# A change to a kernel

A Trainium2 kernel in raw Bass. Each change is traced through the code before it is run; then its result is given, and at the end why.

## The inputs

The reference program's inputs, by name, type and shape:

~~~text
x: float32 [6250, 256]
src: int32 [100000]
dst: int32 [100000]
edge_weight: float32 [100000]
L0_gnn_eps: float32 [1]
L0_gnn_W1: float32 [256, 256]
L0_gnn_b1: float32 [256]
L0_gnn_g1: float32 [256]
L0_gnn_be1: float32 [256]
L0_gnn_W2: float32 [256, 256]
L0_gnn_b2: float32 [256]
L0_gnn_g2: float32 [256]
L0_gnn_be2: float32 [256]
L0_ffn_Wr: float32 [256, 8]
L0_ffn_br: float32 [8]
L0_ffn_ln_g: float32 [8, 256]
L0_ffn_ln_b: float32 [8, 256]
L0_ffn_W1: float32 [8, 256, 1024]
L0_ffn_b1: float32 [8, 1024]
L0_ffn_W2: float32 [8, 1024, 256]
L0_ffn_b2: float32 [8, 256]
L1_gnn_c1_w1: float32 [256, 256]
L1_gnn_c1_b1: float32 [256]
L1_gnn_c1_w2: float32 [256, 256]
L1_gnn_c1_b2: float32 [256]
L1_gnn_c1_g: float32 [256]
L1_gnn_c1_b: float32 [256]
L1_gnn_bn1_g: float32 [256]
L1_gnn_bn1_b: float32 [256]
L1_gnn_c2_w1: float32 [256, 256]
L1_gnn_c2_b1: float32 [256]
L1_gnn_c2_w2: float32 [256, 256]
L1_gnn_c2_b2: float32 [256]
L1_gnn_c2_g: float32 [256]
L1_gnn_c2_b: float32 [256]
L1_gnn_bn2_g: float32 [256]
L1_gnn_bn2_b: float32 [256]
L1_ffn_sW1: float32 [256, 256]
L1_ffn_sb1: float32 [256]
L1_ffn_sW2: float32 [256, 128]
L1_ffn_sb2: float32 [128]
L1_ffn_sW3: float32 [128, 256]
L1_ffn_sb3: float32 [256]
L1_ffn_eW1: float32 [4, 256, 128]
L1_ffn_eb1: float32 [4, 128]
L1_ffn_eW2: float32 [4, 128, 64]
L1_ffn_eb2: float32 [4, 64]
L1_ffn_eW3: float32 [4, 64, 256]
L1_ffn_eb3: float32 [4, 256]
L1_ffn_gW: float32 [256, 4]
L1_ffn_gb: float32 [4]
~~~

## The kernel

This version passes the check below. Parts that the changes do not touch are left out, as marked.

~~~python
from contextlib import ExitStack
import numpy as np
import concourse.bass as bass
from concourse import mybir
F32 = mybir.dt.float32
I32 = mybir.dt.int32
I16 = mybir.dt.int16
BF16 = mybir.dt.bfloat16
ALU = mybir.AluOpType
ACT = mybir.ActivationFunctionType
AX = mybir.AxisListType
P = 128
N = 6250
D = 256
KD = D // P
NB = 50
FULL = N // P
REST = N - FULL * P
BLK = 2 * P
NJ = NB // 2
LAST = N - (NJ - 1) * BLK
EDGES = 100000
SRC, DST, WEIGHT = range(3)
EPT = 784
G = 4
NG = EPT // G
GE = G * P
GR = NG // 2
RING = 7
LEAD = 3
UN = 6
LR = RG = 3
COPIES = 3
MSG = LR * G * D
X_PART = 16
PROW = 6 * 2 * GE + 17 * D
SUM_ROWS = NB * P + P
ZERO = 17 * D
EPS = 1e-5
E8, H = 8, 1024
KH = H // P
TOK = 256
MT = (2 * N - E8) // TOK + E8
SPARE = P
TOKEN_ROWS = NB * P
WIDE_ROW = D + 2
COLS = MT * TOK // P
SLOTS_FFN = 4
STEPS_MIN = -(-2 * N // (TOK * SLOTS_FFN))
BIG = 1e4
CLAMPED = "node numbers are clamped to 0..N-1 before the ranges are made"
ROUNDED = "the first round is 0 or NQ"
NQ = 11
NA = NQ * RING
HALF = -(-NA // 2)
SIDE = 3
KG = 2 * HALF
KC = KG * G
STREAMS = ((0, 2), (1, 7))
TOP = max(t0 + w for t0, w in STREAMS)
MID = 19200
REC = 2 * P + 2
HALVES = 2 * HALF
ZS, ZW = KG // SIDE - 1, ((1, 512), (4, 448))
FEED = {"summed_product": (0, 2), "norm_product": (2, 8), "norm_to_rows": (8, 14), "router": (14, 23),
        "expert_ffn": (23, 72), "combine_message": (72, HALVES)}
FEED_STEPS = 11
def take(eng, sem, n=1):
    eng.wait_ge(sem, n)
    eng.sem_inc(sem, -n)
def chain(eng, ins, sem):
    ins.then_inc(sem, 1)
    take(eng, sem)
class Chip:
    pass
def stage(nc, fn, name):
    with ExitStack() as ctx:
        tag, used = f"{name}{nc.next_id()}", []
        def sb(what, shape, dt=F32):
            return ctx.enter_context(nc.sbuf_tensor(f"{tag}_{what}", shape, dt))
        def sem(what):
            used.append(nc.alloc_semaphore(f"{tag}_{what}"))
            return used[-1]
        with nc.Block(no_gpsimd_drain=True) as block:
            fn(block, sb, sem)
        nc.clear_and_free_semaphores(used)
        nc.all_engine_barrier()
def flat(t):
    return t[:].rearrange("p a b -> p (a b)")
def carve(area, start, shape):
    size = int(np.prod(shape))
    v = area[:, start:start + size]
    if len(shape) == 2:
        v = v.rearrange("p (a b) -> p a b", b=shape[1])
    if len(shape) == 3:
        v = v.rearrange("p (a b c) -> p a b c", b=shape[1], c=shape[2])
    return v
def tile_at(t, i):
    return t[:, bass.ds(i, 1), :].rearrange("p a d -> p (a d)")
LIST_BANKS = 6
def pair_rows(c, s):
    t0, w = STREAMS[s]
    return c.pair_dram[s][0:NB * P * w, :].rearrange("(p n) d -> p (n d)", p=P)
class Feed:
    def __init__(self, sem, slots):
        self.slots = slots
        self.rec_in = [sem(f"rec_in{r}") for r in range(len(slots))]
        self.rec_free = [sem(f"rec_free{r}") for r in range(len(slots))]
        self.landed = [sem(f"pair_landed{s}") for s in range(2)]
        self.clear = sem("pair_clear")
def feed_slots(area, at, n):
    return [carve(area, at + r * 2 * REC, (2, REC)) for r in range(n)]
def load_record(eng, c, f, n, r):
    records = c.rec_dram.rearrange("(s u) h p w -> p s (u h) w", s=2)
    eng.dma_start(f.slots[r], records[:, :, bass.ds(n, 1), :].rearrange("p s a w -> p s (a w)")).then_inc(f.rec_in[r], 16)
def add_pairs(pool, c, f, n, r, k, before):
# ... lines 117 to 124 left out
    goal = f.slots[r][:, s, 2 * P:REC].bitcast(I32)
    pool.indirect_dma_start(c.pair_dram[s], bass.IndirectOffsetOnAxis(ap=goal[:, j:j + 1], axis=0),
                            f.slots[r][:, s, j * P:(j + 1) * P], None, compute_op=ALU.add).then_inc(f.landed[s], 16)
# ... lines 128 to 130 left out
def feed_all(pool, c, f, count):
    R = len(f.slots)
# ... lines 133 to 136 left out
def prepare(nc, c, a):
    def run(block, sb, sem):
        af = flat(c.A)
        names = ("src", "dst", "edge_weight")
        order = (DST, SRC, WEIGHT)
        size = 2 * GE
        raw = [af[0:GR, i * size:(i + 1) * size] for i in range(3)]
        raw = [raw[0].bitcast(I32), raw[1].bitcast(I32), raw[2]]
# ... lines 145 to 147 left out
        hi_i = af[:, 2 * EPT:3 * EPT].bitcast(I32)
        by_lane = lambda t: t.rearrange("r (h j p) -> r h j p", h=2, j=G)
        by_edge = lambda t: t.rearrange("r (h p j) -> r h j p", h=2, j=G)
        range_f, range_i = sb("range_f", [GR, 2, 2]), sb("range_i", [GR, 2, 2], I32)
# ... lines 152 to 158 left out
        def load_x(eng, lo, hi, part):
            eng.dma_start(c.X[:, lo:hi, :], a["x"][lo * P:hi * P, :].rearrange("(t p) d -> p t d", p=P)).then_inc(c.x_in[part], 16)
# ... lines 161 to 200 left out
        def _(pool):
# ... lines 202 to 205 left out
            pool.iota(spare[:], pattern=[[0, 1]], base=NB * P, channel_multiplier=1,
                      allow_small_or_imprecise_dtypes=True).then_inc(spare_made, 1)
            pool.wait_ge(made, 3)
            pool.affine_select(out=c.ident[:], in_=c.ident[:], compare_op=ALU.not_equal, fill=1.0,
                               base=0, pattern=[[-1, P]], channel_multiplier=1).then_inc(consts, 1)
            pool.affine_select(out=c.upper[:], in_=c.upper[:], compare_op=ALU.is_gt, fill=0.0,
                               base=0, pattern=[[1, P]], channel_multiplier=-1).then_inc(consts, 1)
            pool.iota(c.iota[:], pattern=[[1, P]], base=0, channel_multiplier=0,
                      allow_small_or_imprecise_dtypes=True).then_inc(consts, 1)
            pool.iota(c.node[:], pattern=[[P, NB]], base=0, channel_multiplier=1,
                      allow_small_or_imprecise_dtypes=True).then_inc(consts, 1)
            pool.iota(c.first[:], pattern=[[P, NB]], base=0, channel_multiplier=0,
# ... lines 218 to 221 left out
            for lo, hi in ((0, 96), (96, REST)):
                pool.dma_start(c.X[lo:hi, FULL, :], a["x"][FULL * P + lo:FULL * P + hi, :]).then_inc(c.x_in[3], 16)
# ... lines 224 to 238 left out
        def _(dve):
# ... lines 240 to 243 left out
            dve.memset(c.X[:, FULL:NB, :], 0.0).then_inc(v, 1)
# ... lines 245 to 255 left out
            dve.tensor_reduce(range_f[:, :, 0], keys, AX.X, ALU.min).then_inc(v, 1)
            dve.tensor_reduce(range_f[:, :, 1], keys, AX.X, ALU.max).then_inc(v, 1)
            take(dve, v, 2)
            chain(dve, ts(range_f[:], range_f[:], 0.0, float(N - 1), ALU.max, ALU.min), v)
            chain(dve, ts(range_f[:, :, 1], range_f[:, :, 1], float(P), None, ALU.add), v)
# ... lines 261 to 279 left out
            row_of, other = c.row_of, c.other
# ... lines 281 to 284 left out
            ts(row_of, c.edges[:, SRC, :], float(NB), None, ALU.mult).then_inc(v, 1)
            take(dve, v, 3)
            chain(dve, ts(hi_i, hi_i, P.bit_length() - 1, None, ALU.logical_shift_right), v)
            chain(dve, dve.scalar_tensor_tensor(row_of, hi_i, float(1 - P * NB), row_of, ALU.mult, ALU.add), v)
            dve.wait_ge(spare_made, 1)
            ts(other, row_of, -1.0, spare[:, 0:1], ALU.mult, ALU.add).then_inc(v, 1)
            dve.wait_ge(range_spread, 1)
            dve.tensor_copy(c.dst_ranges[:], c.ps[6][:, 0:NG * 2]).then_inc(v, 1)
            ts(first_node[:], first, float(P), None, ALU.mult).then_inc(v, 1)
# ... lines 294 to 296 left out
def load_w(eng, c, slot, w_dram):
    eng.dma_start(c.w[slot][:], w_dram.rearrange("(k p) n -> p k n", p=P)).then_inc(c.w_in[slot], 16)
# ... lines 299 to 302 left out
def scattered_sum(nc, c, a):
# ... lines 304 to 306 left out
    def run(block, sb, sem):
# ... lines 308 to 310 left out
        same = [carve(tf, at + h * GE, (G, P)) for h in range(LR)]
# ... lines 312 to 317 left out
        goal, idx = sb("goal", [P, LR, G]), sb("idx", [P, LR, G], I32)
# ... lines 319 to 331 left out
        x_rows, x_cols, seven = sb("x_rows", [P, 2, D]), sb("x_cols", [P, 2 * KD, P]), c.ps[7]
# ... lines 333 to 354 left out
        first_tile, tile_i, tile_f = sb("first_tile", [P, KG]), sb("tile_i", [P, KC], I32), sb("tile_f", [P, KC])
# ... lines 356 to 368 left out
        def centre(act, tiles):
            for t in tiles:
                act.activation(c.X[:, t, :], c.X[:, t, :], ACT.Identity, bias=minus_mean[:, t:t + 1]).then_inc(centred, 1)
# ... lines 372 to 378 left out
        def in_order(eng, ahead_of, now, after=lambda n: None, beside=lambda i, h: None, side=lambda i, h: None):
# ... lines 380 to 405 left out
        def _(sp):
            def lane(i, h):
# ... lines 408 to 420 left out
            for h in range(LR, UN):
                lane(0, h)
            for h in range(LR):
                lane(1, h)
# ... lines 425 to 430 left out
            for h in range(LR, UN):
                lane(1, h)
# ... lines 433 to 435 left out
            with sp.Fori(2, ZS + 2) as i:
                for h in range(UN):
                    lane(i, h)
# ... lines 439 to 444 left out
            with sp.Fori(ZS + 2, LOOPS) as i:
                for h in range(UN):
                    lane(i, h)
            for h in range(TAIL):
                lane(LOOPS, h)
# ... lines 450 to 456 left out
        def _(pool):
# ... lines 458 to 487 left out
            for n in range(2):
                tiles, rows = first_rows[n]
                for t in tiles:
                    ins = pool.tensor_scalar(rows[:, (t - tiles[0]) * D:(t - tiles[0] + 1) * D], c.X[:, t, :], grown[:, t:t + 1], None, ALU.mult)
# ... lines 492 to 503 left out
        def _(act):
# ... lines 505 to 530 left out
            def x_beside(i, h):
                if h == 0:
                    act.copy(x_rows[:], c.X[:, bass.ds(i * 2, 2), :]).then_inc(x_rows_ready, 1)
# ... lines 534 to 539 left out
            def side_beside(i, h):
# ... lines 541 to 545 left out
                act.copy(record[r][:, :, 2 * P:REC].bitcast(I32), goal_key[:, r, :].rearrange("p (h j) -> p h j", h=2))
# ... lines 547 to 561 left out
            def first_sum(n):
                tiles, rows = first_rows[n]
                for t in tiles:
                    ins = act.activation(rows[:, (t - tiles[0]) * D:(t - tiles[0] + 1) * D], c.X[:, t, :], ACT.Copy, scale=grown[:, t:t + 1])
# ... lines 566 to 591 left out
        def _(pe):
# ... lines 593 to 598 left out
            def rows_of(b, s, p, first):
                take(pe, coef_ready[p])
                for j in range(G):
                    mm = pe.matmul(out[s][j // 2][:, j % 2 * D:(j % 2 + 1) * D], coef[p][:, j * P:(j + 1) * P], tile_at(c.X, b),
# ... lines 603 to 659 left out
        def _(dve):
            tt, ts = dve.tensor_tensor, dve.tensor_scalar
            def lane_firsts(i, h):
                g, r = i * UN + h, h % LR
                lane = lanes_of(c, h)
                dve.wait_ge(c.lane_in[h], i * 16 + 16)
                take(dve, same_free[r])
                for j in range(G):
                    ins = dve.scalar_tensor_tensor(same[r][:, j, :], lane[:, j * P:(j + 1) * P], c.edges[:, SRC, bass.ds(g * G + j, 1)],
# ... lines 669 to 671 left out
                chain(dve, dve.tensor_reduce(seen[:], same[r], AX.X, ALU.add), v)
                chain(dve, dve.scalar_tensor_tensor(moved[:], seen[:], 1.5, c.other[:, bass.ds(g * G, G)], ALU.is_gt, ALU.mult), v)
                tt(goal[:, r, :], moved[:], c.row_of[:, bass.ds(g * G, G)], ALU.add).then_inc(goal_ready[r], 1)
            def pick(g, s, key):
                for j in range(G):
                    ins = ts(picks[s][:, j, :], c.iota[:], key(j), c.edges[:, WEIGHT, bass.ds(g * G + j, 1)], ALU.is_equal, ALU.mult)
# ... lines 678 to 694 left out
            def keys_first():
# ... lines 696 to 698 left out
                chain(dve, dve.scalar_tensor_tensor(by_group(absolute), bcast(first_tile[:], G), float(P), by_group(c.edges[:, DST, 0:KC]),
# ... lines 700 to 703 left out
            def keys_second():
                for s, (t0, w) in enumerate(STREAMS):
                    ts(columns(tile_f, s), columns(tile_f, s), float(t0), float(t0 + w - 1), ALU.max, ALU.min).then_inc(v, 1)
                    ts(spare_key[:, s:s + 1], c.node[:, 0:1], float(NB * P * w - MID), None, ALU.add).then_inc(v, 1)
                take(dve, v, 4)
                chain(dve, dve.scalar_tensor_tensor(local, tile_f[:], -float(P), absolute, ALU.mult, ALU.add), v)
                for s, (t0, w) in enumerate(STREAMS):
                    ts(columns(tile_f, s), columns(tile_f, s), -float(t0 + MID), None, ALU.add).then_inc(v, 1)
                ts(absolute, local, 0.0, None, ALU.is_lt).then_inc(v, 1)
                take(dve, v, 3)
                for s, (t0, w) in enumerate(STREAMS):
                    dve.scalar_tensor_tensor(columns(keys, s), columns(c.row_of, s), float(w), columns(tile_f, s), ALU.mult, ALU.add).then_inc(v, 1)
# ... lines 716 to 719 left out
                dve.tensor_reduce(outside[:], absolute[:, 0:NA * G], AX.X, ALU.add).then_inc(v, 1)
                take(dve, v, 3)
                dve.sem_inc(keys_set, 1)
            def keys_third():
# ... lines 724 to 728 left out
                ts(c.first_round[:, 0:1], inside[:], float(NQ), None, ALU.mult).then_inc(v, 1)
                ts(c.first_round[:, 1:2], inside[:], -float(NQ), float(NG // RING - 1), ALU.mult, ALU.add).then_inc(v, 1)
# ... lines 731 to 734 left out
            def side_prepare(i, r):
# ... lines 736 to 743 left out
                chain(dve, dve.tensor_reduce(seen_key[:], same_key[r], AX.X, ALU.add), v)
                chain(dve, dve.scalar_tensor_tensor(moved_key[:], seen_key[:], 1.5, other_key[:, bass.ds(g * G, G)], ALU.is_gt, ALU.mult), v)
                dve.scalar_tensor_tensor(goal_key[:, r, :], moved_key[:], float(MID), keys[:, bass.ds(g * G, G)], ALU.add, ALU.add)
            def side_picks(i, r):
                g = i * SIDE + r - SIDE
                for j in range(G):
                    ins = ts(key_picks[r][:, j, :], c.iota[:], local[:, bass.ds(g * G + j, 1)], weight[:, bass.ds(g * G + j, 1)],
# ... lines 751 to 784 left out
            def statistics():
# ... lines 786 to 790 left out
                for t in late:
                    if t not in late_act:
                        ts(c.X[:, t, :], c.X[:, t, :], minus_mean[:, t:t + 1], None, ALU.add).then_inc(centred, 1)
# ... lines 794 to 803 left out
def stat_tile(dve, c, t):
    return dve.bn_stats(c.st[:, bass.ds(t, 1), :].rearrange("p a s -> p (a s)"), tile_at(c.X, t))
# ... lines 806 to 822 left out
def norm_block(act, c, out, j):
    for q in range(2):
        t = j * 2 + q
        ins = act.activation(out[:, q, :], tile_at(c.X, t), ACT.Identity,
                             bias=c.shift[:, bass.ds(t, 1)], scale=c.rstd[:, bass.ds(t, 1)])
    return ins
def norm_tile(dve, out, c, t, scale):
    return dve.tensor_scalar(out, tile_at(c.X, t), c.mean[:, bass.ds(t, 1)], scale[:, bass.ds(t, 1)],
# ... lines 831 to 834 left out
def segment_sum(nc, c, edges, take_from, add_to, ranges, next_slot, next_w):
    def run(block, sb, sem):
# ... lines 837 to 839 left out
        idx, edge = sb("idx", [P, RING, G], I32), sb("edge", [P, RING, 3, G])
# ... lines 841 to 953 left out
        def _(dve):
            def matrices(h, skip, s):
                cols = c.iota[:][:, None, :].to_broadcast([P, G, P])
# ... lines 957 to 1078 left out
        first, last = FEED["summed_product"]
# ... lines 1080 to 1208 left out
        first, last = FEED["norm_product"]
# ... lines 1210 to 1278 left out
def norm_to_rows(nc, c):
    def run(block, sb, sem):
# ... lines 1281 to 1285 left out
        first, last = FEED["norm_to_rows"]
# ... lines 1287 to 1335 left out
        def _(dve):
# ... lines 1337 to 1339 left out
            def add(j, s):
                x = c.X[:, bass.ds(j * 2, 2), :]
# ... lines 1342 to 1399 left out
                        mm = pe.matmul(out[s][:, q * D:(q + 1) * D], col[s][:, k, q * P:(q + 1) * P], w[:, k, :],
                                       start=(k == 0), stop=(k == KD - 1))
                mm.then_inc(prod[s], 1)
            pe.wait_ge(*w_ready)
            if from_x:
                ahead(pe, turn_rows, product)
            else:
                blocks(pe, product)
        @block.vector
        def _(dve):
            def copy(s):
                take(dve, turned[s])
                take(dve, col_free[s])
                dve.sem_inc(row_free[s], 1)
                dve.tensor_copy(col[s][:], turn[s][:].rearrange("p (k n) -> p k n", k=KD)).then_inc(col_ready[s], 1)
            def add(j, s):
                take(dve, prod[s])
                dve.sem_inc(col_free[s], 1)
                for q in range(2):
                    dve.tensor_tensor(tile_at(rows, j * 2 + q), out[s][:, q * D:(q + 1) * D], bias[:], ALU.add).then_inc(kept, 1)
                take(dve, kept, 2)
                dve.sem_inc(out_free[s], 1)
                dve.sem_inc(added, 1)
            for s in range(2):
                dve.sem_inc(col_free[s], 1)
                dve.sem_inc(out_free[s], 1)
            dve.wait_ge(w_in, 16)
            if from_x:
                finish_stats(dve, go, done, c, v)
                for s in range(2):
                    dve.sem_inc(row_free[s], 1)
                dve.sem_inc(stats_ready, 1)
                ahead(dve, copy, add)
            else:
                blocks(dve, add)
    stage(nc, run, "message_rows")
def bcast(ap, n):
    return ap[:, :, None].to_broadcast([ap.shape[0], ap.shape[1], n])
def token_rows(c):
    return c.x_dram[SPARE:SPARE + TOKEN_ROWS, :].rearrange("(p t) d -> p (t d)", t=NB)
def router(nc, c):
    HB, HR = 5, 3
    XC = 10
    def run(block, sb, sem):
        ne = E8
        work = flat(c.T)
        n3 = NB * ne
        logit, prob, eid, cand, pick1, pick2 = (carve(work, i * n3, (NB, ne)) for i in range(6))
        small = [carve(work, 6 * n3 + i * NB, (NB,)) for i in range(12)]
        top, total, p1, p2, first = small[:5]
        tot, cum, cum2, pos = (carve(work, 3600 + i * n3, (NB, ne)) for i in range(4))
        v, go, done = (sem(n) for n in ("v", "go", "done"))
        iota_done, exp_go, exp_done = (sem(n) for n in ("iota_done", "exp_go", "exp_done"))
        rank_go, rank_done, summed = sem("rank_go"), sem("rank_done"), sem("summed")
        n2 = NB * 2
        hot_slot = [carve(flat(c.T), 6400 + r * HB * (P + COLS), (HB, P)) for r in range(HR)]
        hot_tile = [carve(flat(c.T), 6400 + r * HB * (P + COLS) + HB * P, (HB, COLS)) for r in range(HR)]
        idx = sb("idx", [P, NB, 2])
        idx_i, lane, column, value = (sb(n, [P, NB, 2], dt) for n, dt in (("idx_i", I32), ("lane", F32), ("column", F32), ("value", F32)))
        slots = sb("slots", [P, COLS])
        lane_i, full, over = (sb(n, sh, dt) for n, sh, dt in (("lane_i", [P, NB, 2], I32), ("full", [P, COLS], F32), ("over", [P, COLS], F32)))
        row_of, old_mean = sb("row_of", [P, NB]), sb("old_mean", [P, NB])
        scale2, shift2 = (sb(n, [P, NB]) for n in ("scale2", "shift2"))
        hot_ready, hot_free, listed = ([sem(f"{n}{r}") for r in range(HR)] for n in ("hot_ready", "hot_free", "listed"))
        scale2_ready, x_ready, x_out, gates_ready = (sem(n) for n in ("scale2_ready", "x_ready", "x_out", "gates_ready"))
        end, endi = sb("end", [P, E8]), sb("endi", [P, E8], I32)
        base, end_last = sb("base", [P, E8]), sb("end_last", [P, 1])
        tiles = sb("tiles", [P, COLS])
        tmp_t = sb("tmp_t", [P, MT])
        first_record, last_record = FEED["router"]
        feed = Feed(sem, feed_slots(flat(c.T), 6400 + HR * HB * (P + COLS), 5) + [sb(f"record{r}", [P, 2, REC])[:] for r in range(4)])
        @block.sync
        def _(sp):
            for n in range(last_record - first_record):
                load_record(sp, c, feed, first_record + n, n)
            sp.dma_start(token_rows(c), flat(c.X)).then_inc(x_out, 16)
            sp.dma_start(c.x_dram[0:SPARE, :], c.X[:, 0, :]).then_inc(x_out, 16)
            tokens = c.xn_dram.rearrange("(p t) d -> p t d", t=NB)
            for q in range(NB // XC):
                sp.wait_ge(x_ready, q + 1)
                at = slice(q * XC, (q + 1) * XC)
                sp.dma_start(tokens[:, at, 0:D], c.A[:, at, :]).then_inc(x_out, 16)
            sp.wait_ge(gates_ready, 1)
            sp.dma_start(tokens[:, :, D:D + 2], c.pick[:]).then_inc(x_out, 16)
            sp.wait_ge(x_out, 16 * (NB // XC + 3))
        @block.gpsimd
        def _(pool):
            pool.iota(eid, pattern=[[0, NB], [1, ne]], base=0, channel_multiplier=0,
                      allow_small_or_imprecise_dtypes=True).then_inc(iota_done, 1)
            pool.iota(tiles[:], pattern=[[1, COLS]], base=0, channel_multiplier=0,
                      allow_small_or_imprecise_dtypes=True).then_inc(iota_done, 1)
            pool.iota(row_of[:], pattern=[[1, NB]], base=SPARE, channel_multiplier=NB,
                      allow_small_or_imprecise_dtypes=True).then_inc(iota_done, 1)
            pool.iota(slots[:], pattern=[[0, COLS]], base=0, channel_multiplier=1,
                      allow_small_or_imprecise_dtypes=True).then_inc(iota_done, 1)
            pool.wait_ge(iota_done, 4)
            feed_all(pool, c, feed, last_record - first_record)
        @block.scalar
        def _(act):
            root(act, go, done, c.rstd)
            root(act, go, done, scale2)
            take(act, exp_go)
            act.activation(prob, logit, ACT.Exp).then_inc(exp_done, 1)
            act.wait_ge(scale2_ready, 1)
            for t in range(NB):
                ins = act.activation(c.A[:, t, :], c.X[:, t, :], ACT.Identity,
                                     bias=shift2[:, t:t + 1], scale=scale2[:, t:t + 1])
                if t % XC == XC - 1:
                    ins.then_inc(x_ready, 1)
        @block.tensor
        def _(pe):
            for k in range(KD):
                mm = pe.matmul(c.ps[0][:, 0:ne], c.ones[:], c.router_w[:, k, :], start=(k == 0), stop=(k == KD - 1))
            mm.then_inc(summed, 1)
            take(pe, rank_go)
            pe.matmul(c.ps[4][:, 0:n3], c.upper[:], cand.rearrange("p t e -> p (t e)"), start=True, stop=True)
            pe.matmul(c.ps[5][:, 0:n3], c.ones[:], cand.rearrange("p t e -> p (t e)"), start=True, stop=True).then_inc(rank_done, 1)
            for q in range(n2 // HB):
                r = q % HR
                take(pe, hot_ready[r])
                for u in range(HB):
                    n = q * HB + u
                    mm = pe.matmul(c.ps[6][:, 0:COLS], hot_slot[r][:, u, :], hot_tile[r][:, u, :],
                                   start=(n == 0), stop=(n == n2 - 1))
                mm.then_inc(listed[r] if q >= n2 // HB - HR else hot_free[r], 1)
        @block.vector
        def _(dve):
            tt, ts = dve.tensor_tensor, dve.tensor_scalar
            chain(dve, dve.tensor_copy(old_mean[:], c.mean[:]), v)
            tt(c.x_router[:], c.x_router[:], c.ps[7][:, 0:n3].rearrange("p (t e) -> p t e", e=ne), ALU.add)
            finish_stats(dve, go, done, c, v)
            chain(dve, tt(old_mean[:], old_mean[:], c.mean[:], ALU.subtract), v)
            chain(dve, tt(scale2[:], c.rstd[:], c.rstd[:], ALU.mult), v)
            chain(dve, tt(scale2[:], scale2[:], c.var[:], ALU.mult), v)
            ts(scale2[:], scale2[:], EPS, None, ALU.add).then_inc(go, 1)
            dve.wait_ge(summed, 1)
            chain(dve, tt(logit, bcast(old_mean[:], ne), c.ps[0][:, None, 0:ne].to_broadcast([P, NB, ne]), ALU.mult), v)
            chain(dve, tt(logit, logit, c.x_router[:], ALU.add), v)
            chain(dve, tt(logit, logit, bcast(c.rstd[:], ne), ALU.mult), v)
            chain(dve, tt(logit, logit, c.router_b[:, None, :].to_broadcast([P, NB, ne]), ALU.add), v)
            take(dve, done)
            chain(dve, dve.reciprocal(scale2[:], scale2[:]), v)
            chain(dve, tt(scale2[:], scale2[:], c.rstd[:], ALU.mult), v)
            chain(dve, dve.scalar_tensor_tensor(shift2[:], c.mean[:], -1.0, scale2[:], ALU.mult, ALU.mult), v)
            dve.sem_inc(scale2_ready, 1)
            dve.wait_ge(iota_done, 4)
            chain(dve, dve.tensor_reduce(top, logit, AX.X, ALU.max), v)
            tt(logit, logit, bcast(top, ne), ALU.subtract).then_inc(exp_go, 1)
            take(dve, exp_done)
            chain(dve, dve.tensor_reduce(total, prob, AX.X, ALU.add), v)
            chain(dve, dve.reciprocal(total, total), v)
            chain(dve, tt(prob, prob, bcast(total, ne), ALU.mult), v)
            def choose(pick, p):
                chain(dve, dve.tensor_reduce(p, prob, AX.X, ALU.max), v)
                chain(dve, tt(cand, prob, bcast(p, ne), ALU.is_equal), v)
                chain(dve, dve.scalar_tensor_tensor(cand, cand, -BIG, eid, ALU.mult, ALU.add), v)
                chain(dve, dve.tensor_reduce(first, cand, AX.X, ALU.min), v)
                chain(dve, tt(pick, cand, bcast(first, ne), ALU.is_equal), v)
            choose(pick1, p1)
            chain(dve, dve.scalar_tensor_tensor(prob, pick1, -2.0, prob, ALU.mult, ALU.add), v)
            choose(pick2, p2)
            chain(dve, tt(total, p1, p2, ALU.add), v)
            chain(dve, dve.reciprocal(total, total), v)
            chain(dve, tt(c.pick[:, :, 0], p1, total, ALU.mult), v)
            chain(dve, tt(c.pick[:, :, 1], p2, total, ALU.mult), v)
            chain(dve, tt(c.pick[:, :, 1], c.pick[:, :, 1], c.pick[:, :, 0], ALU.subtract), v)
            dve.sem_inc(gates_ready, 1)
            real = small[7]
            chain(dve, ts(real, c.node[:], float(N), None, ALU.is_lt), v)
            chain(dve, tt(pick1, pick1, bcast(real, ne), ALU.mult), v)
            chain(dve, tt(pick2, pick2, bcast(real, ne), ALU.mult), v)
            tt(cand, pick1, pick2, ALU.add).then_inc(rank_go, 1)
            take(dve, rank_done)
            chain(dve, dve.tensor_copy(tot.rearrange("p t e -> p (t e)"), c.ps[5][:, 0:n3]), v)
            chain(dve, dve.tensor_copy(cum, tot), v)
            here, there = cum, cum2
            step = 1
            while step < NB:
                chain(dve, dve.tensor_copy(there[:, 0:step, :], here[:, 0:step, :]), v)
                chain(dve, tt(there[:, step:NB, :], here[:, step:NB, :], here[:, 0:NB - step, :], ALU.add), v)
                here, there = there, here
                step *= 2
            chain(dve, ts(end[:], here[:, NB - 1, :], 1.0, float(TOK - 1), ALU.max, ALU.add), v)
            chain(dve, dve.tensor_copy(endi[:], end[:]), v)
            chain(dve, ts(endi[:], endi[:], TOK.bit_length() - 1, None, ALU.logical_shift_right), v)
            chain(dve, dve.tensor_copy(end[:], endi[:]), v)
            for e in range(1, E8):
                chain(dve, tt(end[:, e:e + 1], end[:, e:e + 1], end[:, e - 1:e], ALU.add), v)
            chain(dve, ts(end_last[:], end[:, E8 - 1:E8], -1.0, None, ALU.add), v)
            chain(dve, dve.tensor_copy(c.last_step[:], end_last[:]), v)
            chain(dve, ts(c.last_step[:], c.last_step[:], SLOTS_FFN.bit_length() - 1, None, ALU.logical_shift_right), v)
            chain(dve, dve.memset(base[:, 0:1], 0.0), v)
            chain(dve, ts(base[:, 1:E8], end[:, 0:E8 - 1], float(TOK), None, ALU.mult), v)
            chain(dve, tt(pos, here, tot, ALU.subtract), v)
            chain(dve, tt(pos.rearrange("p t e -> p (t e)"), pos.rearrange("p t e -> p (t e)"), c.ps[4][:, 0:n3], ALU.add), v)
            chain(dve, tt(pos, pos, base[:, None, :].to_broadcast([P, NB, E8]), ALU.add), v)
            for i, pick in enumerate((pick1, pick2)):
                chain(dve, tt(pick, pick, pos, ALU.mult), v)
                chain(dve, dve.tensor_reduce(idx[:, :, i], pick, AX.X, ALU.add), v)
            both = lambda t: t[:].rearrange("p t i -> p (t i)")
            chain(dve, dve.tensor_copy(idx_i[:], idx[:]), v)
            ts(lane_i[:], idx_i[:], P - 1, None, ALU.bitwise_and).then_inc(v, 1)
            ts(idx_i[:], idx_i[:], P.bit_length() - 1, None, ALU.logical_shift_right).then_inc(v, 1)
            take(dve, v, 2)
            dve.tensor_copy(lane[:], lane_i[:]).then_inc(v, 1)
            dve.tensor_copy(column[:], idx_i[:]).then_inc(v, 1)
            take(dve, v, 2)
            for i in range(2):
                dve.scalar_tensor_tensor(value[:, :, i], row_of[:], float(i * TOKEN_ROWS), lane[:, :, i],
                                         ALU.add, ALU.subtract).then_inc(v, 1)
                dve.scalar_tensor_tensor(column[:, :, i], column[:, :, i], 1.0, real, ALU.add, ALU.mult).then_inc(v, 1)
            take(dve, v, 4)
            chain(dve, ts(column[:], column[:], -1.0, None, ALU.add), v)
            for q in range(n2 // HB):
                r, at = q % HR, slice(q * HB, (q + 1) * HB)
                if q >= HR:
                    take(dve, hot_free[r])
                tt(hot_slot[r], c.iota[:][:, None, :].to_broadcast([P, HB, P]), bcast(both(lane)[:, at], P), ALU.is_equal)
                for u in range(HB):
                    n = q * HB + u
                    ins = ts(hot_tile[r][:, u, :], tiles[:], both(column)[:, n:n + 1], both(value)[:, n:n + 1], ALU.is_equal, ALU.mult)
                ins.then_inc(hot_ready[r], 1)
            chain(dve, ts(tmp_t[:], tiles[:, 0:MT], end[:, 0:1], None, ALU.is_ge), v)
            for e in range(1, E8 - 1):
                chain(dve, dve.scalar_tensor_tensor(tmp_t[:], tiles[:, 0:MT], end[:, e:e + 1], tmp_t[:], ALU.is_ge, ALU.add), v)
            chain(dve, dve.tensor_copy(c.tile_expert[:], tmp_t[:]), v)
            for r in range(HR):
                take(dve, listed[r])
            chain(dve, dve.scalar_tensor_tensor(full[:], c.ps[6][:, 0:COLS], 0.25, slots[:], ALU.add, ALU.add), v)
            chain(dve, ts(c.rank[:], full[:], float(SPARE + TOKEN_ROWS), None, ALU.is_ge), v)
            chain(dve, dve.scalar_tensor_tensor(full[:], c.rank[:], -float(TOKEN_ROWS), full[:], ALU.mult, ALU.add), v)
            dve.tensor_copy(c.out_idx[:], full[:]).then_inc(v, 1)
            ts(over[:], full[:], -float(SPARE), 0.0, ALU.add, ALU.max).then_inc(v, 1)
            take(dve, v, 2)
            chain(dve, dve.tensor_copy(c.in_idx[:], over[:]), v)
    stage(nc, run, "router")
def expert_ffn(nc, c, a):
    SLOTS = SLOTS_FFN
    LOADS = 4 * 16
    last_step = lambda eng: eng.value_load(c.last_step[0:1, 0:1], min_val=STEPS_MIN - 1, max_val=MT // SLOTS - 1)
    def run(block, sb, sem):
        tf, af = flat(c.T), flat(c.A)
        WW = KD * H
        places = [(tf, 0), (tf, 2 * WW), (af, 0), (af, 2 * WW)]
        w1 = [carve(area, o, (KD, H)) for area, o in places]
        w2 = [carve(area, o + WW, (KH, D)) for area, o in places]
        hid = carve(tf, 4 * WW, (KH, TOK))
        xs = [carve(tf, 4 * WW + KH * TOK + s * 2 * WIDE_ROW, (2, WIDE_ROW)) for s in range(SLOTS)]
        gate = sb("gate", [P, SLOTS, 2])
        rest = af[:, 4 * WW:]
        ys = [carve(rest, s * 2 * D, (2, D)) for s in range(SLOTS)]
        b2 = [carve(rest, (2 * SLOTS + s) * D, (D,)) for s in range(SLOTS)]
        xe = carve(rest, 3 * SLOTS * D, (KD, TOK))
        par = [carve(rest, 3 * SLOTS * D + KD * TOK + s * (2 * KD + KH), (2 * KD + KH,)) for s in range(SLOTS)]
        turn, ph, py = c.ps[0], c.ps[1:3], c.ps[3:5]
        slots = lambda name: [sem(f"{name}{s}") for s in range(SLOTS)]
        slot_in, y_done, y_free, y_out = (slots(n) for n in ("slot_in", "y_done", "y_free", "y_out"))
        rows_in, in_ready, weights_free = (slots(n) for n in ("rows_in", "in_ready", "weights_free"))
        ring_in, ring_out = (sb(n, [P, SLOTS, 2], I32) for n in ("ring_in", "ring_out"))
        turned, xe_ready, h_ready, g_ready, y_read = (sem(n) for n in ("turned", "xe_ready", "h_ready", "g_ready", "y_read"))
        v, y_sum = sem("v"), sem("y_sum")
        first_record, last_record = FEED["expert_ffn"]
        feed = Feed(sem, [sb(f"record{r}", [P, 2, REC])[:] for r in range(SLOTS)])
        assert last_record - first_record == 1 + (FEED_STEPS + 1) * SLOTS and FEED_STEPS < STEPS_MIN - 1
        @block.sync
        def _(sp):
            def load(i, s):
                e = sp.value_load(c.tile_expert[0:1, bass.ds(i, 1)], min_val=0, max_val=E8 - 1)
                one = lambda t: t[bass.ds(e, 1)]
                sp.dma_start(w1[s], one(a["L0_ffn_W1"]).rearrange("e (k p) h -> p (e k) h", p=P)).then_inc(slot_in[s], 16)
                sp.dma_start(w2[s], one(a["L0_ffn_W2"]).rearrange("e (k p) d -> p (e k) d", p=P)).then_inc(slot_in[s], 16)
                sp.dma_start(par[s], one(c.expert_dram).rearrange("e p w -> p (e w)")).then_inc(slot_in[s], 16)
                sp.dma_start(b2[s], one(a["L0_ffn_b2"]).to_broadcast([P, D])).then_inc(slot_in[s], 16)
            for s in range(SLOTS):
                load(s, s)
            for n in range(SLOTS):
                load_record(sp, c, feed, first_record + n, (n - 1) % SLOTS)
            load_w(sp, c, 0, a["L1_gnn_c1_w1"])
            load_w(sp, c, 1, a["L1_gnn_c1_w2"])
            take(sp, feed.rec_free[SLOTS - 1])
            load_record(sp, c, feed, first_record + SLOTS, SLOTS - 1)
            with sp.Fori(1, FEED_STEPS) as q:
                for s in range(SLOTS):
                    take(sp, weights_free[s])
                    load(q * SLOTS + s, s)
                    take(sp, feed.rec_free[s])
                    load_record(sp, c, feed, q * SLOTS + (first_record + 1 + s), s)
            with sp.Fori(FEED_STEPS, last_step(sp) + 1) as q:
                for s in range(SLOTS):
                    take(sp, weights_free[s])
                    load(q * SLOTS + s, s)
            for s in range(SLOTS):
                take(sp, feed.rec_free[s])
                load_record(sp, c, feed, first_record + 1 + FEED_STEPS * SLOTS + s, s)
        @block.gpsimd
        def _(pool):
            def gather(s, t):
                pool.indirect_dma_start(xs[s][:, t, :], None, c.xn_dram,
                                        bass.IndirectOffsetOnAxis(ap=ring_in[:, s, t:t + 1], axis=0)).then_inc(rows_in[s], 16)
            def scatter(s, t):
                pool.indirect_dma_start(c.x_dram, bass.IndirectOffsetOnAxis(ap=ring_out[:, s, t:t + 1], axis=0),
                                        ys[s][:, t, :], None, compute_op=ALU.add).then_inc(y_out[s], 16)
            for s in range(SLOTS):
                take(pool, in_ready[s])
                for t in range(2):
                    gather(s, t)
            def pairs(q, s, k):
                add_pairs(pool, c, feed, q * SLOTS + (1 + s), s, k, (s - 1) % SLOTS)
            def tile(q, s, pairs):
                take(pool, y_done[s])
                scatter(s, 0)
# ... lines 1711 to 1725 stand in the diff
            with pool.Fori(0, FEED_STEPS) as q:
                for s in range(SLOTS):
                    tile(q, s, pairs)
            end_feed(pool, feed, 1 + FEED_STEPS * SLOTS)
            pool.sem_inc(feed.rec_free[SLOTS - 1], 1)
            with pool.Fori(FEED_STEPS, last) as q:
                for s in range(SLOTS):
                    tile(q, s, lambda q, s, k: None)
            for s in range(SLOTS):
                for k in range(4):
                    add_pairs(pool, c, feed, 1 + FEED_STEPS * SLOTS + s, s, k, None)
                take(pool, y_done[s])
                for t in range(2):
                    scatter(s, t)
                    pool.wait_ge(y_out[s], last * 32 + 16 * (t + 1))
                    pool.sem_inc(y_free[s], 1)
            end_feed(pool, feed, last_record - first_record)
        @block.scalar
        def _(act):
            with act.Fori(0, last_step(act) + 1) as q:
                for s in range(SLOTS):
                    for k in range(KH):
                        take(act, h_ready)
                        if k == 0:
                            act.wait_ge(slot_in[s], q * LOADS + LOADS)
                        act.activation(hid[:, k, :], ph[k % 2][:, 0:TOK], ACT.Gelu,
                                       bias=par[s][:, 2 * KD + k:2 * KD + k + 1]).then_inc(g_ready, 1)
        @block.tensor
        def _(pe):
            def turn_x(q, s):
                pe.wait_ge(rows_in[s], q * 32 + 32)
                turn_to_cols(pe, c, xs[s], turn).then_inc(turned, 1)
            def body(q, s, more=True):
                take(pe, xe_ready)
                pe.wait_ge(slot_in[s], q * LOADS + LOADS)
                for k in range(KH):
                    if k >= 2:
                        take(pe, g_ready)
                    for d in range(KD):
                        mm = pe.matmul(ph[k % 2][:, 0:TOK], w1[s][:, d, k * P:(k + 1) * P], xe[:, d, :],
                                       start=(d == 0), stop=(d == KD - 1))
                    mm.then_inc(h_ready, 1)
                if more:
                    turn_x(q + (s + 1) // SLOTS, (s + 1) % SLOTS)
                take(pe, y_read)
                for k in range(KH):
                    if k >= KH - 2:
                        take(pe, g_ready)
                    for t in range(2):
                        mm = pe.matmul(py[t][:, 0:D], hid[:, k, t * P:(t + 1) * P], w2[s][:, k, :],
                                       start=(k == 0), stop=(k == KH - 1))
                mm.then_inc(y_sum, 1)
            turn_x(0, 0)
            last = last_step(pe)
            with pe.Fori(0, last) as q:
                for s in range(SLOTS):
                    body(q, s)
# ... lines 1783 to 1785 left out
        def _(dve):
# ... lines 1787 to 1799 left out
            def result(q, s, more=True):
# ... lines 1801 to 1803 left out
                take(dve, y_free[s], 2)
# ... lines 1805 to 1818 left out
            for s in range(SLOTS):
                dve.sem_inc(y_free[s], 2)
# ... lines 1821 to 1831 left out
def combine_message(nc, c, w, w_ready, b_dram):
    PARTS = ((0, 6), (6, 16), (16, 26), (26, 38), (38, 50))
    def run(block, sb, sem):
# ... lines 1835 to 1848 left out
        def _(sp):
            for n, (lo, hi) in enumerate(PARTS):
                sp.dma_start(flat(c.X)[:, lo * D:hi * D], token_rows(c)[:, lo * D:hi * D]).then_inc(rows_in[n], 16)
# ... lines 1852 to 1862 left out
        def _(pool):
            tt, ts = pool.tensor_tensor, pool.tensor_scalar
            for n in range(3):
                ts(mask[:, n:n + 1], c.node[:, 0:1], float(n * 32), None, ALU.is_equal).then_inc(made, 1)
# ... lines 1867 to 1974 left out
def tail_slot(p, i):
    blocks_of = lambda n: range(*TAIL_PARTS[n]) if n < len(TAIL_PARTS) else range(0)
    slots = range(len(blocks_of(p)) - 1)
    adds = dict(zip([(u, at) for u in slots for at in "AD"], blocks_of(p + 2)))
    steps = dict(zip([(u, at) for u in slots for at in POINTS],
                     [(kind, b) for b in blocks_of(p + 1) for kind in ("turn", "logits", "list")]))
    return (lambda at: adds.get((i, at))), (lambda at: steps.get((i, at), ("", 0)))
def last_rows_and_mlp(nc, c, a, out_dram):
    ne, W = EN, 2 * max(hi - lo for lo, hi in TAIL_PARTS)
    def run(block, sb, sem):
# ... lines 1985 to 1997 left out
        up, low, wide, six, seven = c.ps[0:3], c.ps[3:5], c.ps[5], c.ps[6], c.ps[7]
# ... lines 1999 to 2017 left out
        last = len(TAIL_PARTS) - 1
        @block.sync
        def _(sp):
# ... lines 2021 to 2027 left out
            for j in range(NJ - 1):
                sp.wait_ge(stored, j + 1)
                sp.dma_start(out_dram[j * BLK:(j + 1) * BLK, :].rearrange("(t p) d -> p t d", p=P),
                             c.X[:, j * 2:j * 2 + 2, :]).then_inc(written, 16)
            sp.wait_ge(stored, NJ)
            for lo, hi in ((0, 96), (96, REST)):
                sp.dma_start(out_dram[FULL * P + lo:FULL * P + hi, :], c.X[lo:hi, FULL, :]).then_inc(written, 16)
# ... lines 2035 to 2038 left out
        def _(pool):
            pool.iota(eid, pattern=[[0, W], [1, ne]], base=0, channel_multiplier=0,
                      allow_small_or_imprecise_dtypes=True).then_inc(made, 1)
            def normalise(blocks):
                for b in blocks:
# ... lines 2044 to 2048 left out
                    for q in range(2):
                        t = b * 2 + q
                        ins = pool.tensor_scalar(row[b % 2][:, q, :], c.X[:, t, :], c.rstd[:, t:t + 1], c.shift[:, t:t + 1],
# ... lines 2052 to 2274 left out
        def _(dve):
            tt = dve.tensor_tensor
            top, total, p1, p2, first, q1, q2 = small
            def rows_added(b):
                if b is None:
                    return
                s, x = b % 2, c.X[:, b * 2:b * 2 + 2, :]
# ... lines 2282 to 2305 left out
            def maxima(p):
# ... lines 2307 to 2309 left out
                chain(dve, dve.tensor_reduce(top[:, 0:w], here, AX.X, ALU.max), v_dve)
                tt(prob[:, 0:w, :], here, bcast(top[:, 0:w], ne), ALU.subtract).then_inc(exp_go, 1)
            def choices(p):
                w = 2 * (TAIL_PARTS[p][1] - TAIL_PARTS[p][0])
                pr, ca, t = prob[:, 0:w, :], cand[:, 0:w, :], total[:, 0:w]
                def choose(pick, most):
                    chain(dve, dve.tensor_reduce(most, pr, AX.X, ALU.max), v_dve)
                    chain(dve, tt(ca, pr, bcast(most, ne), ALU.is_equal), v_dve)
                    chain(dve, dve.scalar_tensor_tensor(ca, ca, -BIG, eid[:, 0:w, :], ALU.mult, ALU.add), v_dve)
                    chain(dve, dve.tensor_reduce(first[:, 0:w], ca, AX.X, ALU.min), v_dve)
                    chain(dve, tt(pick, ca, bcast(first[:, 0:w], ne), ALU.is_equal), v_dve)
                take(dve, exp_done)
                chain(dve, dve.tensor_reduce(t, pr, AX.X, ALU.add), v_dve)
# ... lines 2323 to 2348 left out
            def result(j):
                x = c.X[:, j * 2:j * 2 + 2, :]
# ... lines 2351 to 2401 left out
def build(nc, a, out_dram):
# ... lines 2403 to 2417 left out
    c.xn_dram = nc.dram_tensor("xn_rows", (TOKEN_ROWS, WIDE_ROW), F32).ap()
    c.x_dram = nc.dram_tensor("x_rows", (SPARE + TOKEN_ROWS, D), F32).ap()
# ... lines 2420 to 2425 left out
    with ExitStack() as ctx:
        def sb(name, shape, dt=F32):
            return ctx.enter_context(nc.sbuf_tensor(name, shape, dt))
        c.X, c.A = sb("X", [P, NB, D]), sb("A", [P, NB, D])
        c.T = sb("T", [P, KD, NB * P])
        c.iota, c.first = sb("iota", [P, P]), sb("first", [P, NB])
# ... lines 2432 to 2436 left out
        c.dst_ranges = sb("dst_ranges", [P, NG * 2], I32)
        c.row_of, c.other = flat(c.A)[:, 0:EPT], flat(c.A)[:, EPT:2 * EPT]
# ... lines 2439 to 2446 left out
        c.last_step, c.first_round = sb("last_step", [P, 1], I32), sb("first_round", [P, 2], I32)
        c.in_idx, c.out_idx, c.tile_expert = sb("in_idx", [P, COLS], I32), sb("out_idx", [P, COLS], I32), sb("tile_expert", [P, MT], I32)
        c.rank = sb("rank", [P, COLS])
# ... lines 2450 to 2471 left out
def kernel(**inputs):
# ... lines 2473 to 2476 left out
    for name, value in inputs.items():
        v = np.ascontiguousarray(value)
# ... lines 2479 to 2484 left out
~~~

## The check

Each version is built for the chip and then run in the instruction-level simulator with its race detector on. The run must end, and the outputs must be finite and agree with the reference within bounds. A version can fail by a data race, a semaphore race, a deadlock, NaN or inf, wrong values, a read of memory that it has not written, or a refusal by the build. The simulator fills memory that was never written with NaN and refuses most reads of bytes that still belong to an earlier tile.

## Change 1, to the kernel above

~~~diff
--- before.py
+++ after.py
@@ -1711,15 +1711,13 @@
                 take(pool, in_ready[s])
                 gather(s, 0)
                 pairs(q, s, 0)
-                pool.wait_ge(y_out[s], q * 32 + 16)
-                pool.sem_inc(y_free[s], 1)
                 scatter(s, 1)
+                gather(s, 1)
                 pairs(q, s, 1)
-                gather(s, 1)
                 pairs(q, s, 2)
+                pairs(q, s, 3)
                 pool.wait_ge(y_out[s], q * 32 + 32)
-                pool.sem_inc(y_free[s], 1)
-                pairs(q, s, 3)
+                pool.sem_inc(y_free[s], 2)
             last = last_step(pool)
             for k in range(4):
                 add_pairs(pool, c, feed, 0, SLOTS - 1, k, None)
~~~

### Trace

1. The diff is one hunk in `tile(q, s, pairs)` on the Pool queue. It removes `pool.wait_ge(y_out[s], q * 32 + 16)` and the first `pool.sem_inc(y_free[s], 1)`. It moves `gather(s, 1)` ahead of `pairs(q, s, 1)`, and `pairs(q, s, 3)` ahead of the remaining `y_out` wait. It merges the two `y_free` increments into one of 2. Touched: `y_out[s]`, `y_free[s]`, `rows_in[s]`, `xs[s][:, 1, :]`, `ys[s]`, `c.x_dram`, and the pair feed. No shapes change.

2. `y_free[s]` count. The vector side does `take(dve, y_free[s], 2)` and is primed with `dve.sem_inc(y_free[s], 2)`. Trip q=0 now adds 2 once instead of 1+1, and the tail still adds 1 per `t`. The take needs 2 in both versions, so the sums match. The increment follows `y_out[s] >= q*32+32`, so both reads of `ys[s]` have ended before the slot is handed back.

3. `y_out[s]` values. Each scatter adds 16. With q=0 the wait is for 32, with q=5 for 192, and at q=last-1 for `last*32`. Both scatters now share the semaphore while in flight. Can 32 be met early? Only the two full increments of 16 reach it, because no later scatter of this slot is issued before the wait. The tail then waits `last*32+16` and `last*32+32`, one scatter at a time. No semaphore race lies here.

4. `gather(s, 1)` moved earlier. It writes `xs[s][:, 1, :]` and reads `ring_in[:, s, 1:2]`. The prologue does one `take(pool, in_ready[s])` and then gathers both halves, so a single `in_ready[s]` covers both. In `tile` that take stands before `gather(s, 0)`, hence also before the moved gather. `turn_x` waits for `rows_in[s] >= q*32+32`, both gathers together. This move closes on the `in_ready` take.

5. `pairs(q, s, 3)` moved ahead of the wait. The order k = 0, 1, 2, 3 is kept, and its destination `c.pair_dram` is not `c.x_dram`. The inner waits of `add_pairs` are left out of the page; the printed part increments `f.landed[s]`, which does not concern `y_out`. Nothing that pair 3 needs is produced by the `y_out` wait in the printed lines, so no new cycle appears.

6. The two scatters. `scatter` is `indirect_dma_start(c.x_dram, ... ring_out[:, s, t:t + 1] ..., compute_op=ALU.add)`. Before the change, `wait_ge(y_out[s], q * 32 + 16)` stood between `scatter(s, 0)` and `scatter(s, 1)`. Now `take(in_ready)`, `gather(s, 0)` and `pairs(q, s, 0)` stand between them, and no printed line among these waits for `y_out`. Being on one queue is not an order: the Trainium skill's DMA page says that two DMAs through the same engine are not ordered, and that an accumulating DMA beside another access of the same bytes must wait for the earlier one's semaphore.

7. Do the two touch the same bytes? A token has a given expert at most once, so real rows in halves 0 and 1 of a tile differ. Padding is another matter. `full` is `c.ps[6] + 0.25 + slots`, and an unfilled entry leaves `ps[6]` at 0, so `out_idx` becomes the lane number p, a spare row in 0..127. That value is the same for column 2i and column 2i+1. When an expert's last 256-row tile holds fewer than 128 tokens, say 40, half 0 has lanes 40..127 padded and half 1 has all lanes padded. Both then add into `c.x_dram` rows 40..127.

8. Does such a tile fall inside `tile()` and not just in the tail? The tail, which kept its waits, handles only the last four tiles. There are 2N = 12500 rows over eight experts, about 1562 each, with a remainder anywhere in 1..256. Seven of the experts end their tiles mostly before the last step. At least one remainder below 128 among them is very likely. If the detector takes the whole `c.x_dram` as the footprint of an indirect write, every trip collides, starting with q=0, s=0.

9. Effect on values. `token_rows` starts at row SPARE, so spare rows are not among the rows that the combine reads, and a lost padding add would not show as wrong output. The fault is the unordered read-modify-write itself.

10. Weighing. The semaphore counts, the gather move and the feed order hold. The one fault is the pair of accumulating scatters in flight on the same spare rows with the `y_out` wait gone. The forecast is a data race on `c.x_dram`, reported in the expert loop; the remaining doubt is whether the detector orders two DMAs of one queue.

Verdict before the run: it fails with a data race (chance of passing: 13 in 100).

### Result

The version failed with a data race.

~~~text
RaceCondition: Single-core race (core 0)
READ(x_rows) without proper synchronization with prior op WRITE(x_rows) that updates expert_ffn13747_y_out2 to 208, but this READ only waited on expert_ffn13747_y_out2 >= 192 since its last clear or decrement (151 increments before that are not counted). Both are SDMA packets (numbered per (queue, engine) ring, over the whole run, in the order their producers registered them): prior is packet #1112 on SWDGE queue 0 (qPoolDynamic) engine 8; current is packet #1115 on SWDGE queue 0 (qPoolDynamic) engine 8: same ring (engine 8), but no packet from #1112 up to (not including) #1115 carries DMB, an [cut]
Prior Instruction I-14367 :  PL DMACopy out=[dt.float32@x_rows_set:[[256, 6528], [1, 256]]] in=[dt.float32@A_set+9216:[[12800, 128], [1, 256]], dt.int32@expert_ffn13747_ring_out_set+4:[[8, 128], [1, 1]], R[Pool_last_index_14365]] queue=qPoolDynamic mode=Copy oob_is_err=True cce_op=AluOpType.add single_packet=False ant_dge_precooked=False  update:S[expert_ffn13747_y_out2]+=16
Current Instruction I-14386 :  PL DMACopy out=[dt.float32@x_rows_set:[[256, 6528], [1, 256]]] in=[dt.float32@A_set+9472:[[12800, 128], [1, 256]], dt.int32@expert_ffn13747_ring_out_set+5:[[8, 128], [1, 1]], R[Pool_last_index_14384]] queue=qPoolDynamic mode=Copy oob_is_err=True cce_op=AluOpType.add single_packet=False ant_dge_precooked=False  update:S[expert_ffn13747_y_out2]+=16
~~~

## Trying a fix

Step 6 found it. `ring_out_set+4` and `+5` are `scatter(2, 0)` and `scatter(2, 1)` at q=6: the first raises `y_out2` to 208, while the second rests on 192 from q=5. The removed wait must return before `scatter(s, 1)`. The message is cut after "DMB, an".

~~~diff
--- before.py
+++ after.py
@@ -1712,4 +1712,5 @@
                 gather(s, 0)
                 pairs(q, s, 0)
+                pool.wait_ge(y_out[s], q * 32 + 16)
                 scatter(s, 1)
                 gather(s, 1)
~~~

At q=6 the wait is for 208, so the first accumulate has landed before the second is issued; the kept wait for 224 closes the tile before the next slot scatters. The early `gather(s, 1)`, the early fourth pair and the single `y_free` increment of 2 stay. The DVE takes 2 at once, so no count changes. The remaining risk is a left-out wait in `add_pairs` or a hidden reader of `xs[s]`, both unlikely to matter. Chance of passing: 93 in 100.

The patched version passed the check.

The run confirms that this wait closes the race; the patched version was not run on a chip. It cures the fault and gives up the overlap of a tile's two scatters, while the moved gather, the early fourth pair and the merged increment stay. "must return" is too strong: by the printed code the padding of the two halves could also be given separate spare rows, which needs more than the 128 rows of `SPARE`. The forecast left open the unprinted waits of `add_pairs`.

## Why change 1 failed

The deciding rule is the Trainium skill's DMA page: nothing holds the bytes between an accumulate's read and its write, so a second accumulate on them waits for the first one's semaphore. In the passing kernel the deleted `y_out` wait did this.

On a chip (not run) an add could be lost, but by the printed code only in rows that `token_rows` excludes; reads in left-out lines are unknown.

The trace in hindsight. The forecast was right. Steps 6 and 7 decided it, and the values of step 3 hold. Step 8's "very likely" rested on a guess about remainders; the report agrees with it. Its condition of a whole-tensor footprint would have every trip collide from q=0, s=0, but the report came only in a later trip, which speaks against it. The message names no rows, so the spare rows rest on step 7's reading of the code. Step 10's doubt, whether the detector orders two DMAs of one queue, is settled for this pair: it does not order the second's read after the first's write, even on one ring. Step 5 left the inner waits of `add_pairs` open, as they are not printed; the patched version keeps that move and passed.

To carry over. When a wait between an accumulating DMA and another access is removed, check whether the two can touch the same bytes; for indirect DMAs, compare the rows in their index lists, padding entries included. Sharing one queue does not order a later DMA's read after an earlier DMA's write.
